# A change to a kernel

A Trainium2 kernel in raw Bass. Each change is traced through the code before it is run; then its result is given, and at the end why.

## The inputs

The reference program's inputs, by name, type and shape:

~~~text
r_bottom_output: float32 [512, 128]
ids: int32 [512, 26]
tbl_0: float32 [125000, 128]
tbl_1: float32 [12500, 128]
tbl_2: float32 [1250, 128]
tbl_3: float32 [1000, 128]
tbl_4: float32 [1000, 128]
tbl_5: float32 [1000, 128]
tbl_6: float32 [12500, 128]
tbl_7: float32 [1000, 128]
tbl_8: float32 [1000, 128]
tbl_9: float32 [1250, 128]
tbl_10: float32 [1000, 128]
tbl_11: float32 [12500, 128]
tbl_12: float32 [1250, 128]
tbl_13: float32 [1250, 128]
tbl_14: float32 [12500, 128]
tbl_15: float32 [12500, 128]
tbl_16: float32 [1250, 128]
tbl_17: float32 [1250, 128]
tbl_18: float32 [12500, 128]
tbl_19: float32 [12500, 128]
tbl_20: float32 [1000, 128]
tbl_21: float32 [1250, 128]
tbl_22: float32 [12500, 128]
tbl_23: float32 [1250, 128]
tbl_24: float32 [1000, 128]
tbl_25: float32 [1000, 128]
W_top1: float32 [479, 512]
b_top1: float32 [512]
W_top2: float32 [512, 256]
b_top2: float32 [256]
W_top3: float32 [256, 1]
~~~

## The kernel

This version passes the check below. Lines that stand in the diff are not repeated here, as marked.

~~~python
import concourse.bass as bass
from concourse import mybir
from contextlib import ExitStack
B = 512
D = 128
TABLES = 26
FEATURES = TABLES + 1
TILES = B // 128
LAST = TILES - 1
GROUPS = 32
BANK_GROUPS = GROUPS // 2
ROWS = COLS = FEATURES - 1
KTILES = 4
FIRST = FEATURES - 4 * KTILES
MOVES = [
    (range(7, 11), 0, 10, 0, 14),
    (range(3, 7), 0, 6, 0, 24),
    (range(1, 3), 0, 2, 0, 30)]
WAIT_MOVES = 8
BIAS_QUADRANT, BIAS_ROW = 3, 31
N1, N2 = 512, 256
K2 = N1 // 128
LOOKED_UP = [3, 4, 5, 7, 8, 10, 20, 24, 25]
LOOKED = len(LOOKED_UP)
VOCAB = 1000
VP = 125
# ... lines 27 to 45 stand in the diff
    with ctx:
        def sb(name, shape, dt=fp32):
            return ctx.enter_context(nc.sbuf_tensor(name, shape, dt))
        def pb(name, shape):
            return ctx.enter_context(nc.psum_tensor(name, shape, fp32))
# ... lines 51 to 65 stand in the diff
        bot_hi = sb("bot_hi", [128, TILES, 128], fp32r)
        bot_lo = sb("bot_lo", [128, TILES, 128], fp32r)
        prod = sb("prod", [128, KTILES, 128])
# ... lines 69 to 76 stand in the diff
        b2_lo = sb("b2_lo", [1, N2], fp32r)
        ones = sb("ones", [128, 128])
        ones_r = sb("ones_r", [1, 128], fp32r)
        ident = sb("ident", [128, 128])
        h1 = sb("h1", [128, N1])
        h1T_hi = sb("h1T_hi", [128, K2, 128], fp32r)
        h1T_lo = sb("h1T_lo", [128, K2, 128], fp32r)
        h2w = sb("h2w", [128, N2])
        y = sb("y", [128, TILES])
        pT = [pb(f"pT{i}", [128, 512]) for i in range(2)]
        pG = [pb(f"pG{i}", [128, 2, 512]) for i in range(2)]
        pH1 = pb("pH1", [128, N1])
        pH2 = pb("pH2", [128, N2])
        s_ids = sem("s_ids")
        s_hotids = [sem(f"s_hotids{i}") for i in range(LOOKED)]
        s_tab = [sem(f"s_tab{i}") for i in range(LOOKED)]
        s_tab0_rest = sem("s_tab0_rest")
        s_bot = sem("s_bot")
        s_w = [sem(f"s_w{c}") for c in range(CHUNKS)]
        s_small = sem("s_small")
        s_b2 = sem("s_b2")
# ... lines 98 to 113 stand in the diff
        s_bankv = sem("s_bankv")
        s_banka = sem("s_banka")
        s_bothi = sem("s_bothi")
        s_botlo = sem("s_botlo")
        s_whi = sem("s_whi")
        s_wlo = sem("s_wlo")
        s_gram = sem("s_gram")
        s_gv = sem("s_gv")
        s_ga = sem("s_ga")
        s_stv = sem("s_stv")
        s_sta = sem("s_sta")
        s_moved = sem("s_moved")
        s_movedp = sem("s_movedp")
        s_phi = sem("s_phi")
        s_plo = sem("s_plo")
        s_l1 = sem("s_l1")
        s_h1 = sem("s_h1")
        s_h1p = sem("s_h1p")
        s_h1hi = sem("s_h1hi")
        s_h1lo = sem("s_h1lo")
        s_l2 = sem("s_l2")
# ... lines 135 to 142 stand in the diff
        def bank(t, i):
# ... lines 144 to 158 stand in the diff
            return pG[t % 2][:, half, 0:256].rearrange("p (k b) -> p k b", b=128)
        def first_columns(copy, t, halves, quadrants):
            for s in quadrants:
                last = copy(stage[:, :, 64 * halves[0] + s:64 * (halves[-1] + 1):4].rearrange(
                                "p k (b i) -> p b i k", i=BANK_GROUPS),
                            gram_blocks(t)[32 * s:32 * s + FIRST - 1, halves[0]:halves[-1] + 1, :, 0:FIRST - 1])
            return last
        def last_columns(copy, t, halves, quadrants):
            for s in quadrants:
                for j in range(4):
                    first = FIRST + 4 * j
                    rows = first + 3
                    last = copy(prod[32 * j:32 * j + rows, :, 64 * halves[0] + s:64 * (halves[-1] + 1):4].rearrange(
                                    "p k (b i) -> p b i k", i=BANK_GROUPS),
                                gram_blocks(t)[32 * s:32 * s + rows, halves[0]:halves[-1] + 1, :, first - 1:first + 3])
            return last
        def h1_parts(t):
            if t < LAST:
                return [(pH1[:, :], slice(0, N1))]
            return [(pH1[:, 0:N1 // 2], slice(0, N1 // 2)), (pT[1][:, 0:N1 // 2], slice(N1 // 2, N1))]
        def move(engine, moved, columns, f0, f1, j, row):
            engine.dma_start(prod[32 * j + row:32 * j + row + f1 - f0, 0:len(columns), :],
                             stage[f0:f1, columns[0] - 1:columns[-1], :]).then_inc(moved, 16)
# ... lines 182 to 216 stand in the diff
            for t in range(TILES):
                sp.wait_ge(s_stv, parts_through(t))
                sp.wait_ge(s_sta, parts_through(t))
                if t > 0:
                    sp.wait_ge(s_phi, t)
                    sp.wait_ge(s_plo, t)
                for step in MOVES if t < LAST else MOVES[1:]:
                    move(sp, s_moved, *step)
            sp.wait_ge(s_y, TILES)
            sp.dma_start(out.rearrange("(p t) o -> p (t o)", t=TILES), y[:, :]).then_inc(s_out, 16)
# ... lines 227 to 233 stand in the diff
                                    base=0, pattern=[[-1, 128]], channel_multiplier=1).then_inc(s_ident, 1)
            pool.wait_ge(s_ids, 16)
            for t in range(TILES):
                for i, slots in enumerate(BANKS):
                    if t >= 2:
                        pool.wait_ge(s_bank, 1 + (t - 2) * len(BANKS) + i + 1)
                    for g in slots:
                        f = SLOT_TABLE[g]
                        c = t * TABLES + f
                        nc.gpsimd.indirect_dma_start(
                            out=emb[:, t % 2, g - LOOKED - 1, :], out_offset=None, in_=tables[f],
                            in_offset=bass.IndirectOffsetOnAxis(ap=idx[:, c:c + 1], axis=0),
                        ).then_inc(s_row[t][i], 16)
            pool.wait_ge(s_stv, parts_through(LAST))
            pool.wait_ge(s_sta, parts_through(LAST))
            pool.wait_ge(s_phi, LAST)
            pool.wait_ge(s_plo, LAST)
            move(nc.gpsimd, s_movedp, *MOVES[0])
# ... lines 252 to 258 stand in the diff
                return nc.vector.tensor_tensor(lo, whole, hi, ALU.subtract)
            def low_products(t):
                if t > 0:
                    dve.wait_ge(s_l1, t)
                dve.wait_ge(s_gv, parts_through(t))
                dve.wait_ge(s_phi, t + 1)
                subtract(prod_lo[:, :, :], prod[:, :, :], prod_hi[:, :, :]).then_inc(s_plo, 1)
            def copy_stage(t, halves=(0, 1)):
                dve.wait_ge(s_gram, 2 * t + halves[-1] + 1)
                if t > 0:
                    dve.wait_ge(s_moved, 16 * len(MOVES) * t)
                first_columns(nc.vector.tensor_copy, t, halves, (0, 1)).then_inc(s_stv, 1)
            def copy_products(t, halves=(0, 1)):
                if t == 0:
                    dve.wait_ge(s_prod1, 1)
                else:
                    dve.wait_ge(s_phi, t)
                    dve.wait_ge(s_plo, t)
                last_columns(nc.vector.tensor_copy, t, halves, (0, 1)).then_inc(s_gv, 1)
# ... lines 278 to 284 stand in the diff
                    if t > 0:
                        dve.wait_ge(s_l2, t)
                    subtract(h1T_lo[:, 2 * half:2 * half + 2, :], h1_turned(t, half),
                             h1T_hi[:, 2 * half:2 * half + 2, :]).then_inc(s_h1lo, 1)
            def layer3(t):
                dve.wait_ge(s_l2, t + 1)
                if t > 0:
# ... lines 292 to 321 stand in the diff
            nc.vector.tensor_copy(ones_r[:, :], ones[0:1, :]).then_inc(s_b2, 1)
            nc.vector.tensor_copy(b2_hi[:, :], b2s[:, :]).then_inc(s_b2, 1)
            dve.wait_ge(s_b2, 2)
            subtract(b2_lo[:, :], b2s[:, :], b2_hi[:, :]).then_inc(s_b2, 1)
            copy_bank(1, 0)
            copy_bank(1, 1)
            low_weights(2, 3)
            copy_bank(1, 2)
            copy_bank(1, 3)
            low_weights(3, 4)
            copy_bank(1, 4)
            low_weights(4, KTILES + 1)
            copy_stage(0)
            copy_bank(2, 0)
            copy_bank(2, 1)
            copy_products(0)
            low_products(0)
            copy_stage(1)
            low_weights(KTILES + 1, CHUNKS)
            copy_products(1)
            copy_bank(2, 2)
            low_h1(0)
            copy_bank(2, 3)
            copy_bank(2, 4)
            low_products(1)
            layer3(0)
            copy_stage(2, [0])
            copy_products(2, [0])
            copy_stage(2, [1])
            copy_products(2, [1])
            copy_bank(3, 0)
            copy_bank(3, 1)
            low_h1(1)
            low_products(2)
            copy_bank(3, 2)
            layer3(1)
            copy_bank(3, 3)
            copy_bank(3, 4)
            low_h1(2)
            copy_stage(3, [0])
            copy_products(3, [0])
            copy_stage(3, [1])
            copy_products(3, [1])
            layer3(2)
            low_products(3)
            low_h1(3)
            layer3(3)
# ... lines 369 to 402 stand in the diff
                act.wait_ge(s_gv, parts_through(t))
                act.wait_ge(s_ga, parts_through(t))
                act.wait_ge(s_moved, 16 * (len(MOVES) * (t + 1) - (t == LAST)))
                if t == LAST:
                    act.wait_ge(s_movedp, 16)
                nc.scalar.copy(prod_hi[:, :, :], prod[:, :, :]).then_inc(s_phi, 1)
            def copy_stage(t, halves=(0, 1)):
                act.wait_ge(s_gram, 2 * t + halves[-1] + 1)
                if t > 0:
                    act.wait_ge(s_moved, 16 * len(MOVES) * t)
                first_columns(nc.scalar.copy, t, halves, (2, 3)).then_inc(s_sta, 1)
            def copy_products(t, halves=(0, 1)):
                if t == 0:
                    act.wait_ge(s_prod1, 1)
                else:
                    act.wait_ge(s_phi, t)
                    act.wait_ge(s_plo, t)
                last_columns(nc.scalar.copy, t, halves, (2, 3)).then_inc(s_ga, 1)
            def relu(t, halves=(0, 1)):
                for half in halves:
                    act.wait_ge(s_l1, t + 1 if t < LAST else t + 1 + half)
                    if t > 0:
                        act.wait_ge(s_h1p, 2 * (t - 1) + half + 1)
                    cols = slice(N1 // 2 * half, N1 // 2 * (half + 1))
                    psum = pH1[:, cols] if t < LAST else h1_parts(t)[half][0]
                    nc.scalar.activation(h1[:, cols], psum, ACT.Relu).then_inc(s_h1, 1)
            def high_h1(t, halves=(0, 1)):
                for half in halves:
                    act.wait_ge(s_h1p, 2 * t + half + 1)
                    if t > 0:
                        act.wait_ge(s_l2, t)
                    nc.scalar.copy(h1T_hi[:, 2 * half:2 * half + 2, :], h1_turned(t, half)).then_inc(s_h1hi, 1)
# ... lines 435 to 454 stand in the diff
            copy_bank(1, 1)
            high_weights(2, 3)
            copy_bank(1, 2)
            copy_bank(1, 3)
            high_weights(3, 4)
            copy_bank(1, 4)
            high_weights(4, KTILES + 1)
            copy_stage(0)
            copy_bank(2, 0)
            copy_bank(2, 1)
            copy_products(0)
            high_products(0)
            copy_stage(1)
            high_weights(KTILES + 1, CHUNKS)
            copy_products(1)
            relu(0)
            copy_bank(2, 2)
            high_h1(0)
            copy_bank(2, 3)
            high_products(1)
            copy_bank(2, 4)
            copy_stage(2, [0])
            copy_products(2, [0])
            copy_stage(2, [1])
            copy_products(2, [1])
            relu(1)
            copy_bank(3, 0)
            copy_bank(3, 1)
            high_h1(1)
            high_products(2)
            copy_bank(3, 2)
            copy_bank(3, 3)
            relu(2)
            copy_bank(3, 4)
            high_h1(2)
            copy_stage(3, [0])
            copy_products(3, [0])
            copy_stage(3, [1])
            copy_products(3, [1])
            high_products(3)
            for half in range(2):
                relu(3, [half])
                high_h1(3, [half])
        @block.tensor
        def _(pe):
# ... lines 500 to 518 stand in the diff
                        last = nc.tensor.matmul(gram_blocks(t)[32 * s:32 * s + ROWS, half, i, :],
# ... lines 520 to 535 stand in the diff
                    pe.wait_ge(s_bothi, 1)
                    pe.wait_ge(s_botlo, 1)
# ... lines 538 to 553 stand in the diff
                    layer1_high(t, part)
                    layer1_low(t, part)
            def transpose_h1(t, halves=(0, 1)):
                for half in halves:
                    pe.wait_ge(s_h1, 2 * t + half + 1)
                    for n in range(2):
                        col = 128 * (2 * half + n)
                        last = nc.tensor.transpose(h1_turned(t, half)[:, n, :], h1[:, col:col + 128], ident[:, :])
                    last.then_inc(s_h1p, 1)
            def layer2_high(t, half):
                if half == 0:
                    if t == 0:
                        pe.wait_ge(s_wlo, CHUNKS)
                        pe.wait_ge(s_b2, 3)
                    else:
                        pe.wait_ge(s_y, t)
# ... lines 570 to 580 stand in the diff
            def layer2(t):
                for half in range(2):
                    layer2_high(t, half)
                for half in range(2):
# ... lines 585 to 617 stand in the diff
            transpose_bank(1, 4)
            gram(0, 1)
            transpose_bank(2, 0)
            transpose_bank(2, 1)
            gram(1, 0)
            layer1_bottom(0)
            gram(1, 1)
            layer1_products(0)
            transpose_bank(2, 2)
            transpose_h1(0)
            transpose_bank(2, 3)
            layer2(0)
            transpose_bank(2, 4)
            gram(2, 0)
            layer1_bottom(1)
            gram(2, 1)
            layer1_products(1)
            transpose_bank(3, 0)
            transpose_bank(3, 1)
            transpose_h1(1)
            layer2(1)
            transpose_bank(3, 2)
            layer1_bottom(2)
            layer1_products(2)
            transpose_bank(3, 3)
            transpose_bank(3, 4)
            transpose_h1(2)
            gram(3, 0)
            gram(3, 1)
            layer2(2)
            layer1_bottom(3)
            stay_busy(WAIT_MOVES)
            first, second = h1_parts(3)
            layer1_high(3, first)
            layer1_low(3, first)
            layer1_high(3, second)
            transpose_h1(3, [0])
            layer1_low(3, second)
            layer2_high(3, 0)
            transpose_h1(3, [1])
            layer2_low(3, 0)
            layer2_high(3, 1)
            layer2_low(3, 1)
def weight_rows():
    import numpy as np
    zero = FEATURES * (FEATURES - 1) // 2 + D + 1
    feature = [0] + [f + 1 for f in SLOT_TABLE[1:]]
    rows = np.full((4, 32, KTILES + 1), zero)
    place = {(f, g): ((g - FIRST) // 4, f, (g - FIRST) % 4) for g in range(FIRST, FEATURES) for f in range(g)}
    for columns, f0, f1, j, row in MOVES:
        place.update({(f, g): (j, row + f - f0, k) for k, g in enumerate(columns) for f in range(f0, min(f1, g))})
    for (f, g), at in place.items():
        a, b = sorted((feature[f], feature[g]))
        rows[at] = a * (2 * FEATURES - a - 1) // 2 + b - a - 1
    rows[BIAS_QUADRANT, BIAS_ROW, 0] = zero - 1
    rows = rows.reshape(128, KTILES + 1)
    rows[:, KTILES] = zero - 1 - D + np.arange(D)
    return rows
def kernel(**inputs):
    import numpy as np
    import concourse.bacc as bacc
    from concourse import mybir
    from concourse.bass_utils import run_bass_kernel_spmd as run
    nc = bacc.Bacc("TRN2", target_bir_lowering=False, num_devices=1)
    w1 = np.asarray(inputs["W_top1"])
    b1 = np.asarray(inputs["b_top1"])
    ids = np.asarray(inputs["ids"])
    arrays = {"bottom": inputs["r_bottom_output"], "ids": ids}
    arrays["hot_ids"] = ids.reshape(128, TILES, TABLES).transpose(2, 1, 0)[LOOKED_UP].reshape(LOOKED, B)
    arrays.update({f"tbl_{f}": inputs[f"tbl_{f}"] for f in range(TABLES)})
    arrays["w1"] = np.concatenate([w1, b1[None], np.zeros_like(b1[None])])[weight_rows()]
    arrays.update({"w2": inputs["W_top2"], "b2": inputs["b_top2"], "w3": inputs["W_top3"]})
    arrays = {name: np.ascontiguousarray(a) for name, a in arrays.items()}
    aps = {name: nc.dram_tensor(name, a.shape, mybir.dt.from_np(a.dtype), kind="ExternalInput").ap()
           for name, a in arrays.items()}
    out = nc.dram_tensor("out", (B, 1), mybir.dt.float32, kind="ExternalOutput").ap()
    tower(nc, aps["bottom"], aps["ids"], aps["hot_ids"], [aps[f"tbl_{f}"] for f in range(TABLES)],
          aps["w1"], aps["w2"], aps["b2"], aps["w3"], out)
    r = run(nc, [arrays], core_ids=[0])
    return r.results[0]["out"]
~~~

## The check

Each version is built for the chip and then run in the instruction-level simulator with its race detector on. The run must end, and the outputs must be finite and agree with the reference within bounds. A version can fail by a data race, a semaphore race, a deadlock, NaN or inf, wrong values, a read of memory that it has not written, or a refusal by the build. The simulator fills memory that was never written with NaN and refuses most reads of bytes that still belong to an earlier tile.

## Change 1, to the kernel above

~~~diff
--- before.py
+++ after.py
@@ -27,19 +27,22 @@
 VP_MAIN = VP // 16 * 16
 VK = VOCAB // VP
 FIRST_CHUNKS = 2
-RING = 3
-HOT_RING = 14
+SLOTS = 4
 CHUNKS = KTILES + 1 + 2
-CHUNK_RING = 2 * RING
+PAIRS = [range(0, 1)] + [range(i, i + 2) for i in range(1, LOOKED, 2)]
 SLOT_TABLE = [None] + LOOKED_UP + [f for f in range(TABLES) if f not in LOOKED_UP]
 def parts_through(t):
     return t + 1 + sum(halved <= t for halved in (LAST - 1, LAST))
-def dve_tiles(i):
-    return VK - 1 - i % 2
-def act_tiles_before(i):
-    return i * VK - sum(dve_tiles(j) for j in range(i))
+def table_slot(i):
+    return 0 if i == 0 else (i + 1) % SLOTS
+def pair_slots(pair):
+    return slice(table_slot(pair[0]), table_slot(pair[0]) + len(pair))
+def pair_of(i):
+    return (i + 1) // 2
+def slot_before(i):
+    return {3: 0}.get(i, i - SLOTS)
 BANKS = [range(g, min(g + 4, FEATURES)) for g in range(LOOKED + 1, FEATURES, 4)]
-def tower(nc, bottom, ids, hot_ids, tables, w1, w2, b2, w3, out):
+def tower(nc, bottom, ids, hot_ids, tables, w1_in, w2_in, b2, w3, out):
     fp32, fp32r, i32 = mybir.dt.float32, mybir.dt.float32r, mybir.dt.int32
     ALU, ACT = mybir.AluOpType, mybir.ActivationFunctionType
     ctx = ExitStack()
@@ -51,15 +54,13 @@
         def sem(name):
             return ctx.enter_context(nc.semaphore(name))
         idx = sb("idx", [128, TILES * TABLES], i32)
-        hot = sb("hot", [128, RING, B], i32)
-        row0 = sb("row0", [VP, 1], i32)
-        row0f = sb("row0f", [VP, 1])
-        minus_k = sb("minus_k", [VP, 2])
-        tab = sb("tab", [128, RING, VK, D])
-        tab_hi = sb("tab_hi", [VP, 2, VK, D], fp32r)
-        tab_lo = sb("tab_lo", [VP, 2, VK, D], fp32r)
-        square = sb("square", [VP, B])
-        onehot = sb("onehot", [VP, HOT_RING, B], fp32r)
+        hot = sb("hot", [128, SLOTS, B], i32)
+        row = sb("row", [VP, VK], i32)
+        rowf = sb("rowf", [VP, VK])
+        tab = sb("tab", [128, SLOTS, VK, D])
+        high = sb("high", [128, SLOTS, VK, D], fp32r)
+        low = sb("low", [128, SLOTS, VK, D], fp32r)
+        onehot = sb("onehot", [VP, VK, 2, B], fp32r)
         bot = sb("bot", [128, TILES, D])
         emb = sb("emb", [128, 2, TABLES - LOOKED, D])
         embT = sb("embT", [128, TILES, 128, FEATURES])
@@ -69,8 +70,6 @@
         stage = sb("stage", [FIRST - 1, FIRST - 1, 128])
         prod_hi = sb("prod_hi", [128, KTILES, 128], fp32r)
         prod_lo = sb("prod_lo", [128, KTILES, 128], fp32r)
-        w_hi = sb("w_hi", [128, CHUNKS, N1], fp32r)
-        w_lo = sb("w_lo", [128, CHUNKS, N1], fp32r)
         b2s = sb("b2s", [1, N2])
         w3s = sb("w3s", [128, N2])
         b2_hi = sb("b2_hi", [1, N2], fp32r)
@@ -98,16 +97,13 @@
         s_ident0 = sem("s_ident0")
         s_ident = sem("s_ident")
         s_row0 = sem("s_row0")
-        s_row0f = sem("s_row0f")
-        s_rel = sem("s_rel")
+        s_rowf = sem("s_rowf")
         s_ones = sem("s_ones")
         s_prod1 = sem("s_prod1")
         s_row = [[sem(f"s_row{t}_{k}") for k in range(len(BANKS))] for t in range(TILES)]
         s_tabhi = sem("s_tabhi")
         s_tablo = sem("s_tablo")
-        s_hotv = sem("s_hotv")
-        s_sq = sem("s_sq")
-        s_hota = sem("s_hota")
+        s_hot = sem("s_hot")
         s_look = sem("s_look")
         s_lookc = sem("s_lookc")
         s_bank = sem("s_bank")
@@ -135,8 +131,14 @@
         s_y = sem("s_y")
         s_out = sem("s_out")
         block = ctx.enter_context(nc.Block())
-        w1_hi, w1_lo = w_hi[:, 0:KTILES + 1, :], w_lo[:, 0:KTILES + 1, :]
-        w2_hi, w2_lo = (w[:, KTILES + 1:, :].rearrange("p c (k n) -> p (c k) n", n=N2) for w in (w_hi, w_lo))
+        w_hi, w_lo = (w.rearrange("p s k d -> p (s k d)").rearrange("p (c n) -> p c n", n=N1) for w in (high, low))
+        def chunk_place(c):
+            return (c + SLOTS) % (2 * SLOTS)
+        def w1(split, k):
+            return split[:, chunk_place(k), :]
+        def w2(split, k):
+            half = slice(N2 * (k % 2), N2 * (k % 2 + 1))
+            return split[:, chunk_place(KTILES + 1 + k // 2), half]
         def bank_slots(t, i):
             slots = BANKS[i]
             return embT[:, t, :, slots[0]:slots[-1] + 1].rearrange("d p f -> d f p")
@@ -144,15 +146,19 @@
             return pT[(t * len(BANKS) + i) % 2][:, 0:128 * len(BANKS[i])].rearrange(
                 "d (f p) -> d f p", p=128)
         def hot_rows(i, k):
-            return onehot[:, (i * VK + k) % HOT_RING, :]
-        def wait_hot_free(engine, i, k):
-            if i * VK + k >= HOT_RING:
-                engine.wait_ge(s_look, i * VK + k - HOT_RING + 1)
+            pair = PAIRS[pair_of(i)]
+            return onehot[:, k, i - pair[0], :]
+        def found(n):
+            return pG[n % 2][:, 0:len(PAIRS[n]), :]
         def chunk(c):
-            table = (LOOKED + (c % CHUNK_RING) // 2) % RING
-            return tab[:, table, VK // 2 * (c % 2):VK // 2 * (c % 2 + 1), :].rearrange("p k d -> p (k d)")
-        def even(t, i):
-            return (t * len(BANKS) + i) % 2 == 0
+            place = chunk_place(c)
+            return tab[:, place // 2, VK // 2 * (place % 2):VK // 2 * (place % 2 + 1), :].rearrange("p k d -> p (k d)")
+        def on_dve(t, i):
+            return t > 0 and (t * len(BANKS) + i) % 2 == 0
+        def copied_through(t, i):
+            places = [(u, j) for u in range(TILES) for j in range(len(BANKS))]
+            through = places[:t * len(BANKS) + i + 1]
+            return sum(on_dve(*p) for p in through), sum(not on_dve(*p) for p in through)
         def gram_blocks(t):
             return pG[t % 2][:, :, 0:BANK_GROUPS * COLS].rearrange("p b (i c) -> p b i c", c=COLS)
         def h1_turned(t, half):
@@ -182,35 +188,37 @@
         @block.sync
         def _(sp):
             def load_table(i, p0, p1, k0, k1, loaded):
-                sp.dma_start(tab[p0:p1, i % RING, k0:k1, :], tables[LOOKED_UP[i]].rearrange(
+                sp.dma_start(tab[p0:p1, table_slot(i), k0:k1, :], tables[LOOKED_UP[i]].rearrange(
                     "(p k) d -> p k d", k=VK)[p0:p1, k0:k1, :]).then_inc(loaded, 16)
             def load_lookup(i):
-                if i >= RING:
-                    sp.wait_ge(s_look, (i - RING + 1) * VK)
-                sp.dma_start(hot[:, i % RING, :], hot_ids[i:i + 1, :].broadcast_to([128, B])).then_inc(s_hotids[i], 16)
+                before = slot_before(i)
+                if before >= 0:
+                    sp.wait_ge(s_hot, (pair_of(before) + 1) * VK)
+                sp.dma_start(hot[:, table_slot(i), :],
+                             hot_ids[i:i + 1, :].broadcast_to([128, B])).then_inc(s_hotids[i], 16)
+                if before >= 0:
+                    sp.wait_ge(s_tablo, before + 1)
                 load_table(i, 0, VP_MAIN, 0, VK, s_tab[i])
                 load_table(i, VP_MAIN, VP, 0, VK, s_tab[i])
             def load_weights(c):
-                if c < CHUNK_RING:
-                    sp.wait_ge(s_look, (LOOKED - RING + c // 2 + 1) * VK)
-                else:
-                    sp.wait_ge(s_wlo, c - CHUNK_RING + 1)
+                tables_before = [i for i in range(LOOKED) if table_slot(i) == chunk_place(c) // 2]
+                sp.wait_ge(s_tablo, tables_before[-1] + 1)
                 if c <= KTILES:
-                    dst, src = chunk(c), w1[:, c, :]
+                    dst, src = chunk(c), w1_in[:, c, :]
                 else:
                     dst = chunk(c).rearrange("p (k n) -> p k n", n=N2)
-                    src = w2.rearrange("(k p) n -> p k n", p=128)[:, 2 * (c - KTILES - 1):2 * (c - KTILES), :]
+                    src = w2_in.rearrange("(k p) n -> p k n", p=128)[:, 2 * (c - KTILES - 1):2 * (c - KTILES), :]
                 sp.dma_start(dst, src).then_inc(s_w[c], 16)
             sp.dma_start(idx[:, :], ids.rearrange("(p t) f -> p (t f)", t=TILES)).then_inc(s_ids, 16)
             load_table(0, 0, VP_MAIN, 0, VK // 2, s_tab[0])
             load_table(0, VP_MAIN, VP, 0, VK, s_tab[0])
             load_table(0, 0, VP_MAIN, VK // 2, VK, s_tab0_rest)
-            sp.dma_start(bot[:, :, :], bottom.rearrange("(p t) d -> p t d", t=TILES)).then_inc(s_bot, 16)
             load_lookup(1)
             load_lookup(2)
+            sp.dma_start(bot[:, :, :], bottom.rearrange("(p t) d -> p t d", t=TILES)).then_inc(s_bot, 16)
             sp.dma_start(b2s[:, :], b2.unsqueeze(0)).then_inc(s_small, 16)
             sp.dma_start(w3s[:, :], w3.rearrange("n o -> o n").broadcast_to([128, N2])).then_inc(s_small, 16)
-            for i in range(RING, LOOKED):
+            for i in range(3, LOOKED):
                 load_lookup(i)
             for c in range(CHUNKS):
                 load_weights(c)
@@ -227,7 +235,7 @@
             sp.wait_ge(s_out, 16)
         @block.gpsimd
         def _(pool):
-            nc.gpsimd.iota(row0[:, :], [[0, 1]], base=0, channel_multiplier=VK).then_inc(s_row0, 1)
+            nc.gpsimd.iota(row[:, :], [[1, VK]], base=0, channel_multiplier=VK).then_inc(s_row0, 1)
             nc.gpsimd.memset(ident[:, :], 0.0).then_inc(s_ident0, 1)
             pool.wait_ge(s_ident0, 1)
             nc.gpsimd.affine_select(out=ident[:, :], in_=ident[:, :], compare_op=ALU.not_equal, fill=1.0,
@@ -252,7 +260,7 @@
         @block.vector
         def _(dve):
             def copy_bank(t, i):
-                if even(t, i):
+                if on_dve(t, i):
                     dve.wait_ge(s_bank, 1 + t * len(BANKS) + i + 1)
                     nc.vector.tensor_copy(bank_slots(t, i), bank(t, i)).then_inc(s_bankv, 1)
             def subtract(lo, whole, hi):
@@ -278,7 +286,7 @@
             def low_weights(c0, c1):
                 for c in range(c0, c1):
                     dve.wait_ge(s_whi, c + 1)
-                    subtract(w_lo[:, c, :], chunk(c), w_hi[:, c, :]).then_inc(s_wlo, 1)
+                    subtract(w1(w_lo, c), chunk(c), w1(w_hi, c)).then_inc(s_wlo, 1)
             def low_h1(t):
                 for half in range(2):
                     dve.wait_ge(s_h1hi, 2 * t + half + 1)
@@ -292,30 +300,31 @@
                     dve.wait_ge(s_y, t)
                 nc.vector.scalar_tensor_tensor(out=h2w[:, :], in0=pH2[:, :], scalar=0.0, in1=w3s[:, :],
                                                op0=ALU.max, op1=ALU.mult, accum_out=y[:, t:t + 1]).then_inc(s_y, 1)
-            for m in range(2):
-                nc.vector.memset(minus_k[:, m:m + 1], -float(VK - 2 + m))
+            def low_table(i):
+                dve.wait_ge(s_tabhi, i + 2)
+                subtract(low[0:VP, table_slot(i), :, :], tab[0:VP, table_slot(i), :, :],
+                         high[0:VP, table_slot(i), :, :]).then_inc(s_tablo, 1)
             nc.vector.memset(ones[:, :], 1.0).then_inc(s_ones, 1)
             dve.wait_ge(s_row0, 1)
-            nc.vector.tensor_copy(row0f[:, :], row0[:, :]).then_inc(s_row0f, 1)
-            dve.wait_ge(s_row0f, 1)
-            for i in range(LOOKED):
-                dve.wait_ge(s_hotids[i], 16)
-                nc.vector.tensor_scalar(hot[0:VP, i % RING, :], hot[0:VP, i % RING, :], row0f[:, :], None,
-                                        ALU.subtract).then_inc(s_rel, 1)
-                dve.wait_ge(s_rel, i + 1)
-                for k in range(dve_tiles(i)):
-                    wait_hot_free(dve, i, k)
-                    nc.vector.tensor_scalar(hot_rows(i, k), hot[0:VP, i % RING, :], float(k), None,
-                                            ALU.is_equal).then_inc(s_hotv, 1)
-                dve.wait_ge(s_tabhi, i + 2)
-                if i >= 2:
-                    dve.wait_ge(s_look, (i - 1) * VK)
-                subtract(tab_lo[:, i % 2, :, :], tab[0:VP, i % RING, :, :], tab_hi[:, i % 2, :, :]).then_inc(s_tablo, 1)
-                if 2 <= i < 2 + len(BANKS):
-                    copy_bank(0, i - 2)
+            nc.vector.tensor_copy(rowf[:, :], row[:, :]).then_inc(s_rowf, 1)
+            dve.wait_ge(s_rowf, 1)
+            for n, pair in enumerate(PAIRS):
+                for i in pair:
+                    dve.wait_ge(s_hotids[i], 16)
+                following = PAIRS[n + 1] if n + 1 < len(PAIRS) else []
+                for k in range(VK):
+                    if n > 0:
+                        dve.wait_ge(s_look, (n - 1) * VK + k + 1)
+                    nc.vector.tensor_scalar(onehot[:, k, 0:len(pair), :], hot[0:VP, pair_slots(pair), :],
+                                            rowf[:, k:k + 1], None, ALU.is_equal).then_inc(s_hot, 1)
+                    if n > 0 and k == VK // 2 - 1 and following:
+                        low_table(following[0])
+                if n == 0:
+                    low_table(0)
+                    low_table(following[0])
+                if following:
+                    low_table(following[-1])
             low_weights(0, FIRST_CHUNKS)
-            for i in range(LOOKED - 2, len(BANKS)):
-                copy_bank(0, i)
             dve.wait_ge(s_bothi, 1)
             subtract(bot_lo[:, :, :], embT[:, :, :, 0], bot_hi[:, :, :]).then_inc(s_botlo, 1)
             dve.wait_ge(s_small, 32)
@@ -369,34 +378,32 @@
         @block.scalar
         def _(act):
             def copy_bank(t, i):
-                if not even(t, i):
+                if not on_dve(t, i):
                     act.wait_ge(s_bank, 1 + t * len(BANKS) + i + 1)
                     nc.scalar.copy(bank_slots(t, i), bank(t, i)).then_inc(s_banka, 1)
-            def start_lookup(i):
-                if i >= 2:
-                    act.wait_ge(s_look, (i - 1) * VK)
+            def high_table(i):
+                before = slot_before(i)
+                if before >= 0:
+                    act.wait_ge(s_look, (pair_of(before) + 1) * VK)
                 step = VK // 2 if i == 0 else VK
                 for k in range(0, VK, step):
                     if k == 0:
                         act.wait_ge(s_tab[i], 32)
                     else:
                         act.wait_ge(s_tab0_rest, 16)
-                    nc.scalar.copy(tab_hi[:, i % 2, k:k + step, :], tab[0:VP, i % RING, k:k + step, :]).then_inc(s_tabhi, 1)
-                act.wait_ge(s_rel, i + 1)
-                for k in range(dve_tiles(i), VK):
-                    n = act_tiles_before(i) + k - dve_tiles(i)
-                    if n > 0:
-                        act.wait_ge(s_hota, n)
-                    nc.scalar.activation(square[:, :], hot[0:VP, i % RING, :], ACT.Square,
-                                         bias=minus_k[:, k - VK + 2:k - VK + 3]).then_inc(s_sq, 1)
-                    act.wait_ge(s_sq, n + 1)
-                    wait_hot_free(act, i, k)
-                    nc.scalar.activation(hot_rows(i, k), square[:, :], ACT.Relu,
-                                         bias=ones[0:VP, 0:1], scale=-1.0).then_inc(s_hota, 1)
+                    nc.scalar.copy(high[0:VP, table_slot(i), k:k + step, :],
+                                   tab[0:VP, table_slot(i), k:k + step, :]).then_inc(s_tabhi, 1)
+            def copy_found(n):
+                pair = PAIRS[n]
+                act.wait_ge(s_look, (n + 1) * VK)
+                nc.scalar.copy(embT[:, :, :, 1 + pair[0]:2 + pair[-1]].rearrange("d t p f -> d f (t p)"),
+                               found(n)).then_inc(s_lookc, 1)
             def high_weights(c0, c1):
                 for c in range(c0, c1):
                     act.wait_ge(s_w[c], 16)
-                    nc.scalar.copy(w_hi[:, c, :], chunk(c)).then_inc(s_whi, 1)
+                    tables_before = [i for i in range(LOOKED) if table_slot(i) == chunk_place(c) // 2]
+                    act.wait_ge(s_look, (pair_of(tables_before[-1]) + 1) * VK)
+                    nc.scalar.copy(w1(w_hi, c), chunk(c)).then_inc(s_whi, 1)
             def high_products(t):
                 if t > 0:
                     act.wait_ge(s_l1, t)
@@ -435,20 +442,22 @@
             act.dma_start(hot[:, 0, :], hot_ids[0:1, :].broadcast_to([128, B])).then_inc(s_hotids[0], 16)
             act.wait_ge(s_ones, 1)
             nc.scalar.copy(prod[:, :, :], ones[:, :].unsqueeze(1).broadcast_to([128, KTILES, 128])).then_inc(s_prod1, 1)
-            start_lookup(0)
-            for i in range(LOOKED):
-                if i + 1 < LOOKED:
-                    start_lookup(i + 1)
+            for i in range(3):
+                high_table(i)
+            for n in range(len(PAIRS)):
+                copy_found(n)
+                if n + 2 < len(PAIRS):
+                    for i in PAIRS[n + 2]:
+                        high_table(i)
+                elif n + 2 == len(PAIRS):
+                    high_weights(0, FIRST_CHUNKS)
+                if n == 0:
+                    act.wait_ge(s_bank, 1)
+                    nc.scalar.copy(embT[:, :, :, 0],
+                                   pT[1][:, :].rearrange("d (t p) -> d t p", p=128)).then_inc(s_banka, 1)
                 else:
-                    high_weights(0, FIRST_CHUNKS)
-                if i == 0:
-                    act.wait_ge(s_bank, 1)
-                    nc.scalar.copy(embT[:, :, :, 0], pT[1][:, :].rearrange("d (t p) -> d t p", p=128)).then_inc(s_banka, 1)
-                act.wait_ge(s_look, (i + 1) * VK)
-                nc.scalar.copy(embT[:, :, :, 1 + i], pG[i % 2][:, 0, :].rearrange(
-                    "d (t p) -> d t p", p=128)).then_inc(s_lookc, 1)
-                if 0 < i <= len(BANKS):
-                    copy_bank(0, i - 1)
+                    copy_bank(0, n - 1)
+            copy_bank(0, len(BANKS) - 1)
             act.wait_ge(s_banka, 1)
             nc.scalar.copy(bot_hi[:, :, :], embT[:, :, :, 0]).then_inc(s_bothi, 1)
             copy_bank(1, 0)
@@ -500,19 +509,24 @@
             def transpose_bank(t, i):
                 slots = BANKS[i]
                 pe.wait_ge(s_row[t][i], 16 * len(slots))
-                n = (t * len(BANKS) + i) // 2
-                if not even(t, i):
-                    pe.wait_ge(s_banka, 1 + n)
-                elif n > 0:
-                    pe.wait_ge(s_bankv, n)
+                n = t * len(BANKS) + i - 2
+                if n < 0:
+                    pe.wait_ge(s_banka, 1)
+                else:
+                    by_dve, by_act = copied_through(n // len(BANKS), n % len(BANKS))
+                    if on_dve(n // len(BANKS), n % len(BANKS)):
+                        pe.wait_ge(s_bankv, by_dve)
+                    else:
+                        pe.wait_ge(s_banka, 1 + by_act)
                 for m, g in enumerate(slots):
                     last = nc.tensor.transpose(bank(t, i)[:, m, :], emb[:, t % 2, g - LOOKED - 1, :], ident[:, :])
                 last.then_inc(s_bank, 1)
             def gram(t, half):
                 if half == 0:
-                    copied = (t + 1) * len(BANKS)
-                    pe.wait_ge(s_bankv, (copied + 1) // 2)
-                    pe.wait_ge(s_banka, 1 + copied // 2)
+                    by_dve, by_act = copied_through(t, len(BANKS) - 1)
+                    if by_dve:
+                        pe.wait_ge(s_bankv, by_dve)
+                    pe.wait_ge(s_banka, 1 + by_act)
                 for i in range(BANK_GROUPS):
                     for s in range(4):
                         p = 4 * (half * BANK_GROUPS + i) + s
@@ -520,16 +534,18 @@
                                                 embT[:, t, p, 0:ROWS], embT[:, t, p, 1:FEATURES], start=True, stop=True)
                 last.then_inc(s_gram, 1)
             def high_terms(psum, a_hi, b_hi, b_lo, start, ready):
-                for k in range(b_hi.shape[1]):
+                for k in range(len(b_hi)):
                     ready(k)
-                    nc.tensor.matmul(psum, a_hi[:, k, :], b_hi[:, k, :], start=start and k == 0, stop=False)
-                    nc.tensor.matmul(psum, a_hi[:, k, :], b_lo[:, k, :], start=False, stop=False)
+                    nc.tensor.matmul(psum, a_hi[:, k, :], b_hi[k], start=start and k == 0, stop=False)
+                    nc.tensor.matmul(psum, a_hi[:, k, :], b_lo[k], start=False, stop=False)
             def low_terms(psum, a_lo, b_hi, stop, ready):
-                K = b_hi.shape[1]
-                for k in range(K):
+                for k in range(len(b_hi)):
                     ready(k)
-                    last = nc.tensor.matmul(psum, a_lo[:, k, :], b_hi[:, k, :], start=False, stop=stop and k == K - 1)
+                    last = nc.tensor.matmul(psum, a_lo[:, k, :], b_hi[k], start=False,
+                                            stop=stop and k == len(b_hi) - 1)
                 return last
+            def w1_rows(split, ktiles, cols):
+                return [w1(split, k)[:, cols] for k in ktiles]
             def layer1_bottom(t):
                 if t == 0:
                     pe.wait_ge(s_wlo, KTILES + 1)
@@ -538,16 +554,17 @@
                 else:
                     pe.wait_ge(s_h1, 2 * t)
                 for psum, cols in h1_parts(t):
-                    high_terms(psum, bot_hi[:, t:t + 1, :], w1_hi[:, KTILES:, cols], w1_lo[:, KTILES:, cols], True,
-                               lambda k: None)
-                    low_terms(psum, bot_lo[:, t:t + 1, :], w1_hi[:, KTILES:, cols], False, lambda k: None)
+                    high_terms(psum, bot_hi[:, t:t + 1, :], w1_rows(w_hi, [KTILES], cols),
+                               w1_rows(w_lo, [KTILES], cols), True, lambda k: None)
+                    low_terms(psum, bot_lo[:, t:t + 1, :], w1_rows(w_hi, [KTILES], cols), False, lambda k: None)
             def layer1_high(t, part):
                 psum, cols = part
-                high_terms(psum, prod_hi, w1_hi[:, 0:KTILES, cols], w1_lo[:, 0:KTILES, cols], False,
+                high_terms(psum, prod_hi, w1_rows(w_hi, range(KTILES), cols),
+                           w1_rows(w_lo, range(KTILES), cols), False,
                            lambda k: pe.wait_ge(s_phi, t + 1))
             def layer1_low(t, part):
                 psum, cols = part
-                low_terms(psum, prod_lo, w1_hi[:, 0:KTILES, cols], True,
+                low_terms(psum, prod_lo, w1_rows(w_hi, range(KTILES), cols), True,
                           lambda k: pe.wait_ge(s_plo, t + 1)).then_inc(s_l1, 1)
             def layer1_products(t):
                 for part in h1_parts(t):
@@ -570,11 +587,12 @@
                     nc.tensor.matmul(pH2[:, :], ones_r[:, :], b2_hi[:, :], start=True, stop=False)
                     nc.tensor.matmul(pH2[:, :], ones_r[:, :], b2_lo[:, :], start=False, stop=False)
                 tiles = slice(2 * half, 2 * half + 2)
-                high_terms(pH2[:, :], h1T_hi[:, tiles, :], w2_hi[:, tiles, :], w2_lo[:, tiles, :], False,
+                high_terms(pH2[:, :], h1T_hi[:, tiles, :], [w2(w_hi, k) for k in (2 * half, 2 * half + 1)],
+                           [w2(w_lo, k) for k in (2 * half, 2 * half + 1)], False,
                            lambda k: pe.wait_ge(s_h1hi, 2 * t + half + 1))
             def layer2_low(t, half):
                 tiles = slice(2 * half, 2 * half + 2)
-                last = low_terms(pH2[:, :], h1T_lo[:, tiles, :], w2_hi[:, tiles, :], half == 1,
+                last = low_terms(pH2[:, :], h1T_lo[:, tiles, :], [w2(w_hi, k) for k in (2 * half, 2 * half + 1)], half == 1,
                                  lambda k: pe.wait_ge(s_h1lo, 2 * t + half + 1))
                 if half == 1:
                     last.then_inc(s_l2, 1)
@@ -585,33 +603,40 @@
                     layer2_low(t, half)
             def stay_busy(n):
                 for _ in range(n):
-                    nc.tensor.matmul(pT[0][:, :], w1_hi[:, 0, 0:128], w1_hi[:, 0, :], start=True, stop=True)
-            for i in range(LOOKED):
-                if i >= 2:
-                    pe.wait_ge(s_lookc, i - 1)
+                    nc.tensor.matmul(pT[0][:, :], w1(w_hi, 0)[:, 0:128], w1(w_hi, 0), start=True, stop=True)
+            def look(n, i, k, split, start, stop):
+                return nc.tensor.matmul(found(n)[:, i - PAIRS[n][0], :], split[0:VP, table_slot(i), k, :],
+                                        hot_rows(i, k), start=start, stop=stop)
+            for k in range(VK):
+                pe.wait_ge(s_tabhi, 1 if k < VK // 2 else 2)
+                pe.wait_ge(s_hot, k + 1)
+                look(0, 0, k, high, k == 0, False)
+            pe.wait_ge(s_tablo, 1)
+            for k in range(VK):
+                look(0, 0, k, low, False, k == VK - 1).then_inc(s_look, 1)
+            for n in range(1, len(PAIRS)):
+                pair = PAIRS[n]
+                if n >= 2:
+                    pe.wait_ge(s_lookc, n - 1)
+                pe.wait_ge(s_tablo, pair[-1] + 1)
                 for k in range(VK):
-                    pe.wait_ge(s_tabhi, i + 1 if i == 0 and k < VK // 2 else i + 2)
-                    if k < dve_tiles(i):
-                        pe.wait_ge(s_hotv, i * VK - act_tiles_before(i) + k + 1)
-                    else:
-                        pe.wait_ge(s_hota, act_tiles_before(i) + k - dve_tiles(i) + 1)
-                    nc.tensor.matmul(pG[i % 2][:, 0, :], tab_hi[:, i % 2, k, :], hot_rows(i, k),
-                                     start=(k == 0), stop=False)
-                pe.wait_ge(s_tablo, i + 1)
-                for k in range(VK):
-                    nc.tensor.matmul(pG[i % 2][:, 0, :], tab_lo[:, i % 2, k, :], hot_rows(i, k),
-                                     start=False, stop=(k == VK - 1)).then_inc(s_look, 1)
-                if i == 0:
+                    pe.wait_ge(s_hot, n * VK + k + 1)
+                    for i in pair:
+                        look(n, i, k, high, k == 0, False)
+                    for i in pair:
+                        last = look(n, i, k, low, False, k == VK - 1)
+                    last.then_inc(s_look, 1)
+                if n == 1:
                     pe.wait_ge(s_ident, 1)
                     pe.wait_ge(s_bot, 16)
                     for t in range(TILES):
                         last = nc.tensor.transpose(pT[1][:, 128 * t:128 * (t + 1)], bot[:, t, :], ident[:, :])
                     last.then_inc(s_bank, 1)
-                elif i <= len(BANKS):
-                    transpose_bank(0, i - 1)
+                transpose_bank(0, n - 1)
+            transpose_bank(0, len(BANKS) - 1)
             transpose_bank(1, 0)
             transpose_bank(1, 1)
-            pe.wait_ge(s_lookc, LOOKED)
+            pe.wait_ge(s_lookc, len(PAIRS))
             gram(0, 0)
             transpose_bank(1, 2)
             transpose_bank(1, 3)
~~~

### Trace

1. Hunks in order.
- Constants: `SLOTS = 4`; `PAIRS` = [0], [1,2], [3,4], [5,6], [7,8]; new `table_slot`, `pair_slots`, `pair_of`, `slot_before`. `tower` takes `w1_in`, `w2_in`.
- Buffers: `hot`, `tab`, `high`, `low` get four slots. `onehot` becomes [125, 8, 2, 512]. `row`/`rowf` are [125, 8]. `square`, `minus_k`, `tab_hi/lo` and separate `w_hi/w_lo` go.
- Semaphores: `s_rowf`, `s_hot` replace five old ones.
- Views: weights alias `high`/`low`; `found(n)` is one or two banks of `pG[n % 2]`; tile 0 banks all go to ACT.
- SP: new waits on `s_hot`, `s_tablo`; bottom load moves later. Pool: a wider iota.
- DVE, ACT, PE: lookup loops by pair; weight operands as lists; new bank counts.

2. Space and shapes. `tab`, `high`, `low` take 16384 bytes each, `onehot` 32768, `hot` 8192, `row` and `rowf` 64: 90176. The old group was 6144 + 12288 + 16384 + 2048 + 28672 + 28672 plus a few bytes, about 94200. The total shrinks. PSUM tensors are unchanged.

3. Does the one-hot match the table layout? The load uses `"(p k) d -> p k d"`, so partition p, tile k holds row 8p+k. The iota `[[1, VK]]` with `channel_multiplier=VK` gives 8p+k. `hot` now keeps raw ids, and `ALU.is_equal` compares with `rowf[:, k:k + 1]`, a [125,1] fp32 scalar. Ids below 1000 are exact; the Trainium skill's Vector page gives exactness below 2^24. `rowf` is read after `dve.wait_ge(s_rowf, 1)`, so the same-engine read-after-write has its semaphore.

4. Slots: tables 0..8 sit at 0,2,3,0,1,2,3,0,1. `pair_slots` gives 0:1, 2:4, 0:2, 2:4, 0:2, matching the widths. `slot_before` gives negatives for 0, 1, 2; then 3→0, 4→0, 5→1, 6→2, 7→3, 8→4. Table 4 enters a fresh slot 1, so its wait on table 0 is merely surplus.

5. Can SP overwrite `hot` or `tab` too early? Table 3 waits `s_hot` ≥ 8 (pair 0's comparisons) and `s_tablo` ≥ 1. Table 5 waits 16 and 2; table 8 waits 24 and 5. The subtraction is the last reader of `tab`, and it follows ACT's read through `s_tabhi` ≥ i+2. Table 0 makes two increments there, so i+2 is exact. Those waits cover both buffers.

6. Can `high`/`low` be overwritten under PE? `high_table(3)` waits `s_look` ≥ 8, tables 5 and 6 wait 16, tables 7 and 8 wait 24. Pair 0 raises `s_look` eight times and every later pair eight times, each after that k's last low matmul. MATMULs complete in program order, as the tensor engine page states, so the high reads are finished too. `low_table` inherits this order from `s_tabhi`.

7. One-hot reuse: for n=1 DVE waits for k+1, pair 0's low matmul on that k. For n=4 it waits 24+k+1, pair 3's k. Half 1 of `onehot[:, k]` is first written for pair 1. PE reads it only after `s_hot` ≥ 8n+k+1, and DVE increments once per k. No stale or unwritten entry is reached.

8. Does the circle DVE–ACT–PE–SP lock up?
- First trip: DVE makes 8 one-hots, then `low_table(0)`, `(1)`, `(2)`. ACT produces `high_table` 0..2 first, fed by loads with no waits. PE runs pair 0 and reaches `s_look` 8.
- n=1: DVE after k=3 needs `s_tabhi` ≥ 5. ACT passes `copy_found(0)` and does tables 3 and 4 before waiting for `s_bank` ≥ 1; SP needed only `s_hot` 8 and `s_tablo` 1. DVE then finishes k=4..7, PE finishes pair 1, and the bottom transposes raise `s_bank`.
- n=2: DVE needs tables 5 and 6; ACT has them after `s_look` 16, and SP after `s_hot` 16.
- n=3: tables 7 and 8 follow `s_look` 24. DVE needs nothing of n=4 before them.
- n=4: `following` is empty, so no extra table is touched. PE needs `s_tablo` ≥ 9, reached at the end of DVE's n=3.
Progress is complete.

9. PSUM in the lookup. Each table of a pair has its own bank of `pG[n % 2]`, so its `start` at k=0 clears only its own bits, though the groups interleave. Pair 2 reuses `pG[0]` after `s_lookc` ≥ 1, pair 3 `pG[1]` after 2, pair 4 `pG[0]` after 3. `gram` follows `s_lookc` ≥ 5. ACT's two-bank read is [128, F, 512]; the destination merges (t p), stride 27 with 3456 = 128·27, and matches. The order t·128+p is that of `hot_ids`.

10. Bank copies. Bottom uses `pT[1]`, banka=1. (0,0) goes to `pT[0]`; (0,1) reuses `pT[1]` after banka ≥ 1. (0,2) has n=0 and waits banka ≥ 2; (0,3) waits 3; (0,4) waits 4. (1,0) waits 5 and (1,1) waits 6. (1,2) has n=5, copied by ACT, and waits 7; (1,3) has n=6, copied by DVE, and waits bankv ≥ 1. `gram(0)` needs banka ≥ 6 and skips bankv, rightly. `gram(1)` needs bankv ≥ 2, banka ≥ 9. ACT copies (0,0)..(0,3) in trips n=1..4 and (0,4) after; each `s_bank` value 2..6 is raised by a transpose PE issues without needing a later copy.

11. Are weights placed safely? Chunks 0..6 have places 4,5,6,7,0,1,2, hence slots 2,2,3,3,0,0,1, with last tables 5,5,6,6,7,7,8. `load_weights` waits `s_tablo` ≥ 6,6,7,7,8,8,9. `high_weights` waits `s_look` ≥ 32 for the first four and 40 for the rest. Chunks 0 and 1 run in ACT's n=3, where 32 is already met, while pair 4 reads slots 0 and 1 only. `low_weights` follows `s_whi`, so `low` is free as well. Seven chunks have distinct places, so none needs a ring wait.

12. Are the weight operands right? `w1(w_hi, k)` is [128, 512], all 128 partitions rewritten by the copy from a 128-partition DMA. `w2` for k=0,1 lies in chunk 5 and k=2,3 in chunk 6, halves of 256, as the loads store them. `len(b_hi)` is 1, 4 or 2, so start and stop fall as before. Every fp32r matmul operand is written under an fp32r name.

13. Builder questions. `w.rearrange(...)` is called on the tensor itself rather than on a slice; the programming notes show that form. The axes are contiguous, 4·8·128 = 4096 = 8·512. The three-dimensional comparison and subtraction start at partition 0, legal for DVE.

14. Weighing. No fault was met. The riskiest new access is the weight split written over `high` during the last lookup pair; `act.wait_ge(s_look, (pair_of(tables_before[-1]) + 1) * VK)` closes it. The forecast is that the version passes, with small residual doubt over builder rules on the new views.

Verdict before the run: it passes the check (chance of passing: 88 in 100).

### Result

The version passed the check. It also gave the right result on a Trainium2 chip.

## Why change 1 passed

A near version deadlocked:

~~~text
DeadlockException: Deadlock detected!
simulate(): machine quiescent with 18 timeline(s) still parked — deadlock:
  core 0 I-110: parked on SemWait { wait: SyncWait { sync_type: semaphore, id: 171, ant_name: Some("s_stv"), wait_mode: sem_ge_imm, wait_value: Some(1), wait_reg: None }, receive_overhead_ns: 0 }
  core 0 I-1121: parked on SemWait { wait: SyncWait { sync_type: semaphore, id: 160, ant_name: Some("s_lookc"), wait_mode: sem_ge_imm, wait_value: Some(9), wait_reg: None }, receive_overhead_ns: 12 }
[cut]
~~~

From that version to this one:

~~~diff
--- before.py
+++ after.py
@@ -637,5 +637,5 @@
             transpose_bank(1, 0)
             transpose_bank(1, 1)
-            pe.wait_ge(s_lookc, LOOKED)
+            pe.wait_ge(s_lookc, len(PAIRS))
             gram(0, 0)
             transpose_bank(1, 2)
~~~

The weak place is a count whose unit changed. `s_lookc` used to rise once per looked-up table, nine times. Now `copy_found(n)` ends in `.then_inc(s_lookc, 1)` and is called once per trip of `for n in range(len(PAIRS))`. `PAIRS` is [0], [1,2], [3,4], [5,6], [7,8], so the final value is 5. The printed wait before `gram(0, 0)` is `pe.wait_ge(s_lookc, len(PAIRS))`, which is 5: reachable, and met only after the last copy out of `found(4)`. `gram` therefore neither writes `pG[0]` before that copy nor reads `embT` before its lookup columns are in.

The near version kept `LOOKED` there. Its message shows I-1121 parked on `s_lookc` with value 9, which five increments cannot meet. With PE stopped, `s_gram` never rises and `copy_stage(0)` on DVE cannot raise `s_stv`. I-110, parked on `s_stv` at 1, is likely SP's `sp.wait_ge(s_stv, parts_through(t))` for t = 0, a consequence.

The rule, that a wait must ask for no more than its increments add up to, comes from the code's counts and the message. The waits inside the lookup loop are in the new unit as well: `pe.wait_ge(s_lookc, n - 1)` asks for 1, 2 and 3.

The trace in hindsight. Step 9 decided it: "`gram` follows `s_lookc` ≥ 5". It gives the right value, though it does not write out the sum of one increment for each of five `copy_found` calls. Step 8 traced the lookup loop to its end and rightly found no circle there. Step 14 named the weight split over `high` as the riskiest access; the near version's fault lay instead at the `s_lookc` wait. The result settles the doubt in step 13 about builder rules on the new views.

To carry over. When work is grouped so that a semaphore rises once per pair instead of once per table, recount its total and check every wait on it, the ones after the loop included, against that total.
